# Token phase: TensorE interleaves the patch-embedding fills with the transposes of the previous group's normalised tokens

A Trainium2 kernel in raw Bass, reviewed for correctness before it was run.

## The reference

~~~python
import numpy as np
import jax
import jax.numpy as jnp
def _softmax(x, axis=-1):
    return jax.nn.softmax(x, axis=axis)
def _gelu(x):
    return jax.nn.gelu(x, approximate=True)
def _silu(x):
    return jax.nn.silu(x)
def _sigmoid(x):
    return jax.nn.sigmoid(x)
def _layernorm(x, axis=-1, eps=1e-05):
    m = jnp.mean(x, axis=axis, keepdims=True)
    v = jnp.var(x, axis=axis, keepdims=True)
    return (x - m) / jnp.sqrt(v + eps)
def _scatter_add(tgt, idx, src, axis=0):
    return tgt.at[idx].add(src)
def _segment_sum(src, seg, n):
    return jax.ops.segment_sum(src, seg, n)
kernel_name = 'mk_vit_tower_d1_tok_img512_r4_a7b2cb'
def setup_inputs(seed: int=0):
    np.random.seed(seed)
    _w = jnp.asarray
    def _rec_inputs():
        import jax
        import jax.numpy as jnp
        _rk = jax.random.key(seed)
        x = -0.000190493 + 0.999948 * jax.random.normal(jax.random.fold_in(_rk, 1), (64, 2, 104, 104), jnp.float32)
        return x
    x = _rec_inputs()
    def _L0_tok_setup():
        import jax, jax.numpy as jnp
        import numpy as np
        HP = 4
        PATCH = 8
        EPS = 1e-07
        def _shifts(x):
            h, w = (x.shape[2], x.shape[3])
            pad2 = ((0, 0), (0, 0))
            left_up = jnp.pad(x[:, :, HP:, :w - HP], pad2 + ((0, HP), (HP, 0)))
            right_up = jnp.pad(x[:, :, HP:, HP:], pad2 + ((0, HP), (0, HP)))
            left_down = jnp.pad(x[:, :, :h - HP, :w - HP], pad2 + ((HP, 0), (HP, 0)))
            right_down = jnp.pad(x[:, :, :h - HP, HP:], pad2 + ((HP, 0), (0, HP)))
            return (left_up, right_up, left_down, right_down)
        key = jax.random.key(seed)
        k1, k2, k3, k4 = jax.random.split(key, 4)
        B, C, S = (128, 2, 104)
        embed_dim = 128
        x = jax.random.normal(k1, (B, C, S, S), dtype=jnp.float32)
        gamma = 1.0 + 0.05 * jax.random.normal(k2, (10, S, S), dtype=jnp.float32)
        beta = 0.05 * jax.random.normal(k3, (10, S, S), dtype=jnp.float32)
        W = 0.02 * jax.random.normal(k4, (embed_dim, 10, PATCH, PATCH), dtype=jnp.float32)
        b = jnp.zeros((embed_dim,), dtype=jnp.float32)
        return {'x': x, 'gamma': gamma, 'beta': beta, 'W': W, 'b': b}
    _L0_tok_all = _L0_tok_setup()
    _L0_tok_in = {k: v for k, v in _L0_tok_all.items() if k in ('gamma', 'beta', 'W', 'b')}
    del _L0_tok_all
    def _L0_attn_setup():
        import jax, jax.numpy as jnp
        import numpy as np
        B, S, D = (2, 512, 128)
        H = 8
        G = 4
        LAMBDA_INIT = 0.2
        EPS = 1e-05
        key = jax.random.key(seed)
        ks = jax.random.split(key, 16)
        n = jax.random.normal
        return {'x': n(ks[0], (B, S, D), jnp.float32), 'K1_w': n(ks[1], (D, D), jnp.float32) * 0.02, 'K1_b': n(ks[2], (D,), jnp.float32) * 0.02, 'Q1_w': n(ks[3], (D, D), jnp.float32) * 0.02, 'K2_w': n(ks[4], (D, D), jnp.float32) * 0.02, 'K2_b': n(ks[5], (D,), jnp.float32) * 0.02, 'Q2_w': n(ks[6], (D, D), jnp.float32) * 0.02, 'V_w': n(ks[7], (D, D), jnp.float32) * 0.02, 'lambda_q1': n(ks[8], (H, 1), jnp.float32), 'lambda_k1': n(ks[9], (H, 1), jnp.float32), 'lambda_q2': n(ks[10], (H, 1), jnp.float32), 'lambda_k2': n(ks[11], (H, 1), jnp.float32), 'gn_w': jnp.ones((D,), jnp.float32), 'gn_b': jnp.zeros((D,), jnp.float32), 'out_w': n(ks[12], (D, D), jnp.float32) * 0.02, 'out_b': n(ks[13], (D,), jnp.float32) * 0.02}
    _L0_attn_all = _L0_attn_setup()
    _L0_attn_in = {k: v for k, v in _L0_attn_all.items() if k in ('K1_w', 'K1_b', 'Q1_w', 'K2_w', 'K2_b', 'Q2_w', 'V_w', 'lambda_q1', 'lambda_k1', 'lambda_q2', 'lambda_k2', 'gn_w', 'gn_b', 'out_w', 'out_b')}
    del _L0_attn_all
    def _L0_ffn_setup():
        import jax, jax.numpy as jnp
        import numpy as np
        K = 2
        key = jax.random.key(seed)
        k1, k2, k3, k4 = jax.random.split(key, 4)
        B, L, D, H, E = (8, 256, 128, 256, 16)
        x = jax.random.normal(k1, (B, L, D), dtype=jnp.float32)
        W_gate = jax.random.normal(k2, (D, E), dtype=jnp.float32) * 0.02
        W1 = jax.random.normal(k3, (E, D, H), dtype=jnp.float32) * 0.02
        W2 = jax.random.normal(k4, (E, H, D), dtype=jnp.float32) * 0.02
        return {'x': x, 'W_gate': W_gate, 'W1': W1, 'W2': W2}
    _L0_ffn_all = _L0_ffn_setup()
    _L0_ffn_in = {k: v for k, v in _L0_ffn_all.items() if k in ('W_gate', 'W1', 'W2')}
    del _L0_ffn_all
    return {'x': x, 'L0_tok_gamma': _L0_tok_in['gamma'], 'L0_tok_beta': _L0_tok_in['beta'], 'L0_tok_W': _L0_tok_in['W'], 'L0_tok_b': _L0_tok_in['b'], 'L0_attn_K1_w': _L0_attn_in['K1_w'], 'L0_attn_K1_b': _L0_attn_in['K1_b'], 'L0_attn_Q1_w': _L0_attn_in['Q1_w'], 'L0_attn_K2_w': _L0_attn_in['K2_w'], 'L0_attn_K2_b': _L0_attn_in['K2_b'], 'L0_attn_Q2_w': _L0_attn_in['Q2_w'], 'L0_attn_V_w': _L0_attn_in['V_w'], 'L0_attn_lambda_q1': _L0_attn_in['lambda_q1'], 'L0_attn_lambda_k1': _L0_attn_in['lambda_k1'], 'L0_attn_lambda_q2': _L0_attn_in['lambda_q2'], 'L0_attn_lambda_k2': _L0_attn_in['lambda_k2'], 'L0_attn_gn_w': _L0_attn_in['gn_w'], 'L0_attn_gn_b': _L0_attn_in['gn_b'], 'L0_attn_out_w': _L0_attn_in['out_w'], 'L0_attn_out_b': _L0_attn_in['out_b'], 'L0_ffn_W_gate': _L0_ffn_in['W_gate'], 'L0_ffn_W1': _L0_ffn_in['W1'], 'L0_ffn_W2': _L0_ffn_in['W2']}
def reference(x, L0_tok_gamma, L0_tok_beta, L0_tok_W, L0_tok_b, L0_attn_K1_w, L0_attn_K1_b, L0_attn_Q1_w, L0_attn_K2_w, L0_attn_K2_b, L0_attn_Q2_w, L0_attn_V_w, L0_attn_lambda_q1, L0_attn_lambda_k1, L0_attn_lambda_q2, L0_attn_lambda_k2, L0_attn_gn_w, L0_attn_gn_b, L0_attn_out_w, L0_attn_out_b, L0_ffn_W_gate, L0_ffn_W1, L0_ffn_W2):
    import jax
    import jax.numpy as jnp
    def _L0_tok_ref(x, gamma, beta, W, b):
        import jax, jax.numpy as jnp
        import numpy as np
        HP = 4
        PATCH = 8
        EPS = 1e-07
        def _shifts(x):
            h, w = (x.shape[2], x.shape[3])
            pad2 = ((0, 0), (0, 0))
            left_up = jnp.pad(x[:, :, HP:, :w - HP], pad2 + ((0, HP), (HP, 0)))
            right_up = jnp.pad(x[:, :, HP:, HP:], pad2 + ((0, HP), (0, HP)))
            left_down = jnp.pad(x[:, :, :h - HP, :w - HP], pad2 + ((HP, 0), (HP, 0)))
            right_down = jnp.pad(x[:, :, :h - HP, HP:], pad2 + ((HP, 0), (0, HP)))
            return (left_up, right_up, left_down, right_down)
        lu, ru, ld, rd = _shifts(x)
        concat = jnp.concatenate((x, lu, ru, ld, rd), axis=1)
        mean = jnp.mean(concat, axis=(1, 2, 3), keepdims=True)
        var = jnp.var(concat, axis=(1, 2, 3), keepdims=True)
        normed = (concat - mean) * jax.lax.rsqrt(var + EPS)
        normed = normed * gamma[None] + beta[None]
        y = jax.lax.conv_general_dilated(normed, W, window_strides=(PATCH, PATCH), padding='VALID', dimension_numbers=('NCHW', 'OIHW', 'NCHW'))
        y = y + b[None, :, None, None]
        B, E = (y.shape[0], y.shape[1])
        y = y.reshape(B, E, -1).transpose(0, 2, 1)
        return y
    def _L0_attn_ref(x, K1_w, K1_b, Q1_w, K2_w, K2_b, Q2_w, V_w, lambda_q1, lambda_k1, lambda_q2, lambda_k2, gn_w, gn_b, out_w, out_b):
        import jax, jax.numpy as jnp
        import numpy as np
        B, S, D = (2, 512, 128)
        H = 8
        G = 4
        LAMBDA_INIT = 0.2
        EPS = 1e-05
        b, s, d = x.shape
        hd = d // H
        def heads(t):
            return t.reshape(b, s, H, hd).transpose(0, 2, 1, 3)
        q1 = heads(x @ Q1_w.T)
        k1 = heads(x @ K1_w.T + K1_b)
        q2 = heads(x @ Q2_w.T)
        k2 = heads(x @ K2_w.T + K2_b)
        v = heads(x @ V_w.T)
        scale = hd ** 0.5
        a1 = jax.nn.softmax(jnp.einsum('bhqd,bhkd->bhqk', q1, k1) / scale, axis=-1)
        a2 = jax.nn.softmax(jnp.einsum('bhqd,bhkd->bhqk', q2, k2) / scale, axis=-1)
        lam = jnp.exp(lambda_q1 * lambda_k1) - jnp.exp(lambda_q2 * lambda_k2) + LAMBDA_INIT
        attn = a1 - lam.reshape(1, H, 1, 1) * a2
        o = jnp.einsum('bhqk,bhkd->bhqd', attn, v)
        o = o.transpose(0, 2, 1, 3).reshape(b, s, d)
        xc = o.transpose(0, 2, 1).reshape(b, G, d // G, s)
        mu = xc.mean(axis=(2, 3), keepdims=True)
        var = xc.var(axis=(2, 3), keepdims=True)
        xn = ((xc - mu) * jax.lax.rsqrt(var + EPS)).reshape(b, d, s)
        xn = xn * gn_w[None, :, None] + gn_b[None, :, None]
        y = xn.transpose(0, 2, 1) @ out_w.T + out_b
        return y
    def _L0_ffn_ref(x, W_gate, W1, W2):
        import jax, jax.numpy as jnp
        import numpy as np
        K = 2
        B, L, D = x.shape
        E = W_gate.shape[1]
        xf = x.reshape(-1, D)
        T = xf.shape[0]
        probs = jax.nn.softmax(xf @ W_gate, axis=-1)
        top_g, top_i = jax.lax.top_k(probs, K)
        gates = jnp.zeros((T, E), dtype=x.dtype).at[jnp.arange(T)[:, None], top_i].set(top_g)
        def step(y, params):
            W1e, W2e, ge = params
            h = jax.nn.gelu(xf @ W1e, approximate=False)
            return (y + ge[:, None] * (h @ W2e), None)
        y0 = jnp.zeros((T, D), dtype=x.dtype)
        y, _ = jax.lax.scan(step, y0, (W1, W2, gates.T))
        return y.reshape(B, L, D)
    h = _L0_tok_ref(x, L0_tok_gamma, L0_tok_beta, L0_tok_W, L0_tok_b)
    h = h + _L0_attn_ref(_layernorm(h, axis=-1), L0_attn_K1_w, L0_attn_K1_b, L0_attn_Q1_w, L0_attn_K2_w, L0_attn_K2_b, L0_attn_Q2_w, L0_attn_V_w, L0_attn_lambda_q1, L0_attn_lambda_k1, L0_attn_lambda_q2, L0_attn_lambda_k2, L0_attn_gn_w, L0_attn_gn_b, L0_attn_out_w, L0_attn_out_b)
    h = h + _L0_ffn_ref(_layernorm(h, axis=-1), L0_ffn_W_gate, L0_ffn_W1, L0_ffn_W2)
    return h
_drawn_inputs = setup_inputs
def setup_inputs(seed=0):
    import zlib
    import numpy as np
    out = dict(_drawn_inputs(seed))
    spreads = {'L0_tok_b': (0.0, 0.1), 'L0_attn_gn_w': (1.0, 0.2), 'L0_attn_gn_b': (0.0, 0.1)}
    factors = {'L0_attn_K1_w': 3.548,
     'L0_attn_K1_b': 8.0,
     'L0_attn_Q1_w': 3.614,
     'L0_attn_K2_w': 4.668,
     'L0_attn_K2_b': 8.0,
     'L0_attn_Q2_w': 4.569,
     'L0_ffn_W_gate': 7.171,
     'L0_ffn_W1': 6.777,
     'L0_ffn_W2': 6.561}
    for name, (base, spread) in spreads.items():
        noise = np.random.default_rng([zlib.crc32(name.encode()), seed]).standard_normal(out[name].shape)
        drawn = base * np.exp(spread * noise) if base else spread * noise
        out[name] = jnp.asarray(drawn.astype(out[name].dtype))
    for name, factor in factors.items():
        out[name] = (out[name] * factor).astype(out[name].dtype)
    return out
~~~

## The kernel before

This version passed the check below.

Parts that the change does not touch are left out, as marked.

~~~python
import concourse.bass as bass
from concourse import mybir
from concourse.bass import ds
from contextlib import ExitStack
F32 = mybir.dt.float32
BF16 = mybir.dt.bfloat16
U32 = mybir.dt.uint32
I32 = mybir.dt.int32
ALU = mybir.AluOpType
ACT = mybir.ActivationFunctionType
AX = mybir.AxisListType
B, C, S = 64, 2, 104
PATCH, HALF = 8, 4
NP = S // PATCH
NT = NP * NP
ND = NP + 1
V = 5
D = 128
GB = 8
NG = B // GB
GT = GB * NT
TT = 104
TPG = GT // TT
NTILES = NG * TPG
TOKENS = B * NT
IMG = PATCH * S
DPAD = IMG + S + IMG + HALF
def wait_value(eng, sem, value, met):
    if met is not None and not isinstance(value, int):
        value = eng.snap(eng.to_reg(value))
        eng.wait_ge(met, 1)
    eng.wait_ge(sem, value)
def wait_count(eng, sem, per, b, n, met=None):
    value = per * b + n
    if isinstance(value, int) and value <= 0:
        return
    wait_value(eng, sem, value, met)
# ... lines 38 to 54 left out
def sb_of(nc, ctx, prefix):
    return lambda name, shape, dt=F32: ctx.enter_context(nc.sbuf_tensor(f"{prefix}_{name}", shape, dt))
def ps_of(nc, ctx, prefix):
    return lambda name, shape, dt=F32: ctx.enter_context(nc.psum_tensor(f"{prefix}_{name}", shape, dt))
def sem_of(nc, ctx, prefix):
    return lambda name: ctx.enter_context(nc.semaphore(f"{prefix}_{name}"))
def token_phase(nc, x, gamma, beta, tok_w, tok_b, edge_masks, ident, hid, xt):
    ctx = ExitStack()
    with ctx:
# ... lines 64 to 69 left out
        dia = [sb(f"dia{u}", [128, GB, ND, ND]) for u in range(2)]
        norm = sb("norm", [128, V, GB, NT])
        gam = sb("gam", [128, V, NT])
        bet = xt[:, 0:V * NT].rearrange("p (v n) -> p v n", v=V)
# ... lines 74 to 90 left out
        tshift = sb("tshift", [TT, TPG])
        xl = [sb(f"xl{u}", [TT, 4, D]) for u in range(2)]
        tp = [ps(f"tp{i}", [128, 4, 128]) for i in range(4)]
        stp = ps("stp", [128, 512])
        yp = [ps(f"yp{i}", [128, 512]) for i in range(2)]
        xp = ps("xp", [128, 4, TT])
        s_const = sem("const")
        s_in = [sem("in0"), sem("in1")]
# ... lines 99 to 106 left out
        s_shift = sem("shift")
        s_norm = sem("norm")
        s_gam = sem("gam")
        s_gamp = sem("gamp")
        s_bet = sem("bet")
        s_rep = sem("rep")
        s_bt = sem("bt")
        s_bias = sem("bias")
        s_yp = sem("yp")
        s_y = sem("y")
        s_tvar = sem("tvar")
        s_trstd = sem("trstd")
        s_tshift = sem("tshift")
        s_xl = sem("xl")
        s_xp = sem("xp")
        s_xpe = sem("xpe")
        s_ts = sem("ts")
        s_tmv = sem("tmv")
        s_pix = sem("pix")
        FILLS = 8
        XFILLS = 4
        PIX_LINKS = 6
        GD = 6
        GP = GB - GD
        def gamma_of(eng, u, b):
            out = norm[:, :, b, :].rearrange("p v (a q) -> p v a q", q=NP)
            gm = gam[:, :, :].rearrange("p v (a q) -> p v a q", q=NP)
            eng.tensor_tensor(out[:, 0], pat[u][:, b, :, :], gm[:, 0], ALU.mult)
# ... lines 135 to 139 left out
        def _(sp):
# ... lines 141 to 144 left out
            sp.dma_start(masks[:, :], edge_masks).then_inc(s_const, 16)
            sp.dma_start(ident[0][:, :], ident[1]).then_inc(s_const, 16)
            def load(g, i, u):
                if isinstance(g, int) and g < 2:
                    sp.wait_ge(s_init, 1)
                wait_count(sp, s_cols, 2, g - 2, 2)
                img = x[ds(g * GB, GB)] if not isinstance(g, int) else x[g * GB:(g + 1) * GB]
                for c in range(C):
                    sp.dma_start(raw_p[u][:, c, :], img[:, c].rearrange("b (p i) w -> b p (i w)", i=PATCH))\
                        .then_inc(s_in[u], 16)
                    o = HALF + c * IMG
                    sp.dma_start(raw_d[u][GB:GB * NP, o:o + IMG],
                                 img[:, c, HALF:S - HALF].rearrange("b (p i) w -> p b (i w)", i=PATCH))\
                        .then_inc(s_in[u], 16)
                    o = HALF + c * IMG
                    h = HALF * S
                    sp.dma_start(raw_d[u][0:GB, o + h:o + 2 * h],
                                 img[:, c, 0:HALF].rearrange("b i w -> b (i w)")).then_inc(s_in[u], 16)
                    sp.dma_start(raw_d[u][GB * NP:GB * ND, o:o + h],
                                 img[:, c, S - HALF:S].rearrange("b i w -> b (i w)")).then_inc(s_in[u], 16)
            rounds(sp, NG, 2, 0, load)
        LOADS = 16 * C * 4
        @block.gpsimd
        def _(pool):
            pool.memset(ones[:, :], 1.0 / 128.0)
            pool.memset(half[:, :], -0.5)
            pool.memset(raw_d[0][:, :], 0.0)
            pool.memset(raw_d[1][:, :], 0.0).then_inc(s_init, 1)
            pool.wait_ge(s_const, 96)
            def order(g, i, u):
                wait_value(pool, s_in[u], LOADS * (i + 1), s_const)
                wait_count(pool, s_tp, FILLS, g - 1, 4, met=s_const)
                for c in range(C):
                    ins = pool.tensor_copy(cols_p[:, :, c, :, :],
                                           raw_p[u][:, c, :].rearrange("p (i q j) -> p q i j", i=PATCH, j=PATCH))
                ins.then_inc(s_cols, 1)
                wait_count(pool, s_tp, FILLS, g - 1, FILLS, met=s_const)
                for c in range(C):
                    o = c * IMG
                    pool.tensor_copy(cols_d[:, 0:NP, c, :, :],
                                     raw_d[u][:, o:o + IMG].rearrange("p (i q j) -> p q i j", i=PATCH, j=PATCH))
                    o += S
                    ins = pool.tensor_copy(cols_d[:, NP, c, :, :],
                                           raw_d[u][:, o:o + IMG].rearrange("p (i w) -> p i w", w=S)[:, :, 0:PATCH])
                ins.then_inc(s_cols, 1)
            def image_power(g):
                wait_count(pool, s_var, 1, g, 1)
                wait_count(pool, s_norm, GB, g - 1, GB)
                pool.tensor_tensor(rstd[:, :], var[:, :], half[:, 0:GB], ALU.pow).then_inc(s_rstd, 1)
            def token_power(g):
                wait_count(pool, s_tvar, 1, g, 1)
                pool.tensor_tensor(trstd[:, :], tvar[:, :], half[0:TT, :], ALU.pow).then_inc(s_trstd, 1)
            def times_gamma(g, u):
                wait_count(pool, s_yp, XFILLS, g - 1, XFILLS)
                wait_count(pool, s_norm, GB, g, GB)
                for b in range(GD, GB):
                    gamma_of(pool, u, b).then_inc(s_gamp, 1)
            def body(g, i, u):
                left = NG if not isinstance(g, int) else NG - g
                times_gamma(g, u)
                if left > 2:
                    order(g + 2, i + 1, u)
                if left > 1:
                    image_power(g + 1)
                token_power(g)
            order(0, 0, 0)
            order(1, 0, 1)
            image_power(0)
            rounds(pool, NG, 2, 2, body)
        def fills():
            for k in range(4):
                yield "p", 4 * k, min(4, NP - 4 * k)
            for k in range(4):
                yield "d", 4 * k, min(4, ND - 4 * k)
        @block.tensor
        def _(pe):
            pe.wait_ge(s_const, 96)
            pe.wait_ge(s_init, 1)
            def turn(g):
                for f, (kind, q0, n) in enumerate(fills()):
                    if f in (0, 4):
                        wait_count(pe, s_cols, 2, g, 1 + f // 4)
                    wait_count(pe, s_tpe, FILLS, g, f - 3)
                    cols, rows = (cols_p, GB * NP) if kind == "p" else (cols_d, GB * ND)
                    for q in range(n):
                        ins = pe.transpose(tp[f % 4][:, q, 0:rows],
                                           cols[:, q0 + q, :, :, :].rearrange("p c i j -> p (c i j)"),
                                           ident[0][0:rows, 0:rows])
                    ins.then_inc(s_tp, 1)
            def stats(g):
                wait_count(pe, s_stat, 1, g, 1)
                pe.matmul(stp[:, 0:2 * GB], ones[:, :], mv[:, :, :].rearrange("p b k -> p (b k)"),
                          start=True, stop=True).then_inc(s_statp, 1)
            def embed(g):
                for k in range(XFILLS):
                    wait_count(pe, s_y, XFILLS, g, k - 1)
                    for t in range(4 * k, min(4 * k + 4, TPG)):
                        images = -(-TT * (t + 1) // NT)
                        wait_count(pe, s_gam, GD, g, min(images, GD))
                        if images > GD:
                            wait_count(pe, s_gamp, GP, g, images - GD)
                        for v in range(V):
                            ins = pe.matmul(yp[k % 2][0:TT, (t - 4 * k) * D:(t - 4 * k + 1) * D],
                                            norm[:, v, :, :].rearrange("p b n -> p (b n)")[:, t * TT:(t + 1) * TT],
                                            w[:, v, :], start=v == 0, stop=v == V - 1)
                    ins.then_inc(s_yp, 1)
            def turn_normed(g):
                for k in range(XFILLS):
                    wait_count(pe, s_xl, XFILLS, g, k + 1)
                    wait_count(pe, s_xpe, XFILLS, g, k)
                    for t in range(4 * k, min(4 * k + 4, TPG)):
                        ins = pe.transpose(xp[:, t - 4 * k, :], xl[k % 2][:, t - 4 * k, :], ident[0][0:TT, 0:TT])
                    ins.then_inc(s_xp, 1)
            def body(g, i, u):
                left = NG if not isinstance(g, int) else NG - g
                if not (isinstance(g, int) and g == 0):
                    turn_normed(g - 1)
                embed(g)
                if left > 1:
                    stats(g + 1)
                if left > 2:
                    turn(g + 2)
            for v in range(V):
                ins = pe.matmul(yp[0][:, 0:NT], w[:, v, :], bet[:, v, :], start=v == 0, stop=v == V - 1)
            ins.then_inc(s_bet, 1)
            pe.wait_ge(s_rep, 1)
            for t in range(TPG):
                ins = pe.transpose(tp[t // 4][0:TT, t % 4, :],
                                   norm[:, 0, :, :].rearrange("p b n -> p (b n)")[:, t * TT:(t + 1) * TT],
                                   ident[0][:, :])
            ins.then_inc(s_bt, 1)
            pe.wait_ge(s_bias, 1)
            turn(0)
            turn(1)
            stats(0)
            rounds(pe, NG, 2, 2, body)
            turn_normed(NG - 1)
        @block.scalar
        def _(act):
            act.wait_ge(s_const, 96)
            def evict(g, u):
                wait_count(act, s_gam, GD, g - 2, GD)
                wait_count(act, s_gamp, GP, g - 2, GP)
                for f, (kind, q0, n) in enumerate(fills()):
                    wait_count(act, s_tp, FILLS, g, f + 1)
                    src = tp[f % 4]
                    if kind == "p":
                        ins = act.activation(pat[u][:, :, :, q0:q0 + n].rearrange("p b a q -> p q (b a)"),
                                             src[:, 0:n, 0:GB * NP], ACT.Copy)
                    else:
                        out = dia[u][:, :, :, :].rearrange("p b a q -> p q a b")
                        src = src[:, :, 0:GB * ND].rearrange("p q (a b) -> p q a b", b=GB)
                        lo, hi = q0, q0 + n
                        if lo == 0:
                            act.activation(out[:, 0], src[:, 0], ACT.Copy, scale=masks[:, 0:1])
                            lo = 1
                        if hi == ND:
                            act.activation(out[:, NP], src[:, NP - q0], ACT.Copy, scale=masks[:, 1:2])
                            hi = NP
                        ins = act.activation(out[:, lo:hi], src[:, lo - q0:hi - q0], ACT.Copy)
                    ins.then_inc(s_tpe, 1)
            def normalise(g, u):
                wait_count(act, s_shift, 1, g, 1)
                for b in range(GB):
                    for buf in (pat[u], dia[u]):
                        ins = act.activation(buf[:, b, :, :], buf[:, b, :, :], ACT.Identity,
                                             bias=shift[:, b:b + 1], scale=rstd[:, b:b + 1])
                    ins.then_inc(s_norm, 1)
            def normalise_tokens(g):
                wait_count(act, s_tshift, 1, g, 1)
                for k in range(XFILLS + 1):
                    if k < XFILLS:
                        for t in range(4 * k, min(4 * k + 4, TPG)):
                            ins = act.activation(xl[k % 2][:, t - 4 * k, :],
                                                 hid[:, ds(g * TPG + t, 1), :].rearrange("p o d -> p (o d)"),
                                                 ACT.Identity, bias=tshift[:, t:t + 1], scale=trstd[:, t:t + 1])
                        ins.then_inc(s_xl, 1)
                    if k > 0:
                        wait_count(act, s_xp, XFILLS, g, k)
                        t0, n = 4 * (k - 1), min(4, TPG - 4 * (k - 1))
                        act.activation(xt[:, ds(g * GT + t0 * TT, n * TT)].rearrange("p (t n) -> p t n", n=TT),
                                       xp[:, 0:n, :], ACT.Copy).then_inc(s_xpe, 1)
            def body(g, i, u):
                left = NG if not isinstance(g, int) else NG - g
                if not (isinstance(g, int) and g == 0):
                    normalise_tokens(g - 1)
                if left > 1:
                    normalise(g + 1, 1 - u)
                if left > 2:
                    evict(g + 2, u)
            evict(0, 0)
            evict(1, 1)
            normalise(0, 0)
            rounds(act, NG, 2, 2, body)
            normalise_tokens(NG - 1)
        @block.vector
        def _(dve):
            dve.wait_ge(s_const, 96)
            def pixel_stats(g, u, images):
                wait_count(dve, s_tpe, FILLS, g, FILLS, met=s_const)
                for b in images:
                    dve.bn_stats(st[:, b, 0, :], pat[u][:, b, :, :].rearrange("p a q -> p (a q)"))
                    for v, (r, c) in enumerate(((1, 0), (1, 1), (0, 0), (0, 1))):
                        ins = dve.bn_stats(st[:, b, v + 1, :], dia[u][:, b, r:r + NP, c:c + NP])
                return ins
            def pixel_sums(ins, link):
                link(ins, met=s_const)
                for b in range(GB):
                    ins = dve.bn_aggr(mv[:, b, :], st[:, b, :, :].rearrange("p v k -> p (v k)"))
                link(ins)
                link(dve.tensor_tensor(mm[:, :], mv[:, :, 0], mv[:, :, 0], ALU.mult))
                dve.tensor_tensor(mv[:, :, 1], mv[:, :, 1], mm[:, :], ALU.add).then_inc(s_stat, 1)
            def pixel_var(g, link):
                wait_count(dve, s_statp, 1, g, 1)
                link(dve.tensor_copy(ms[:, :, :].rearrange("p b k -> p (b k)"), stp[:, 0:2 * GB]))
                link(dve.tensor_tensor(mm[:, :], ms[:, :, 0], ms[:, :, 0], ALU.mult))
                link(dve.tensor_tensor(mm[:, :], ms[:, :, 1], mm[:, :], ALU.subtract))
                dve.tensor_scalar(var[:, :], mm[:, :], 0.0, 1e-7, ALU.max, ALU.add).then_inc(s_var, 1)
            def pixel_shift(g):
                wait_count(dve, s_rstd, 1, g, 1)
                dve.scalar_tensor_tensor(out=shift[:, :], in0=ms[:, :, 0], scalar=-1.0, in1=rstd[:, :],
                                         op0=ALU.mult, op1=ALU.mult).then_inc(s_shift, 1)
            def times_gamma(g, u, images):
                wait_count(dve, s_yp, XFILLS, g - 1, XFILLS)
                for b in images:
                    wait_count(dve, s_norm, GB, g, b + 1)
                    gamma_of(dve, u, b).then_inc(s_gam, 1)
            def put(g, k):
                if k < XFILLS:
                    n = min(4, TPG - 4 * k)
                    wait_count(dve, s_yp, XFILLS, g, k + 1)
                    dve.tensor_tensor(hid[:, ds(g * TPG + 4 * k, n), :],
                                      yp[k % 2][0:TT, 0:n * D].rearrange("p (t d) -> p t d", d=D),
                                      bias13[:, 4 * k:4 * k + n, :], ALU.add).then_inc(s_y, 1)
                if 0 < k <= XFILLS:
                    wait_count(dve, s_y, XFILLS, g, k, met=s_const)
                    for t in range(4 * (k - 1), min(4 * k, TPG)):
                        row = hid[:, ds(g * TPG + t, 1), :].rearrange("p o d -> p (o d)")
                        ins = dve.bn_stats(tst[:, t, :], row)
                    ins.then_inc(s_ts, 1)
                if 1 < k:
                    wait_count(dve, s_ts, XFILLS, g, k - 1, met=s_const)
                    for t in range(4 * (k - 2), min(4 * (k - 1), TPG)):
                        ins = dve.bn_aggr(tmv[:, t, :], tst[:, t, :])
                if k == XFILLS + 1:
                    ins.then_inc(s_tmv, 1)
                    wait_count(dve, s_tmv, 1, g, 1)
# ... lines 392 to 396 left out
            def body(g, i, u):
                more = not (isinstance(g, int) and g + 1 >= NG)
                pix = Chain(dve, s_pix, PIX_LINKS, g + 1)
                times_gamma(g, u, range(2))
                if not (isinstance(g, int) and g == 0):
                    token_shift(g - 1)
                times_gamma(g, u, range(2, GD))
                put(g, 0)
                if more:
# ... lines 406 to 418 left out
            dve.wait_ge(s_bet, 1)
            dve.tensor_copy(norm[:, 0, :, :], yp[0][:, 0:NT].unsqueeze(1).broadcast_to([128, GB, NT])).then_inc(s_rep, 1)
            dve.wait_ge(s_bt, 1)
            for k in range(XFILLS):
                n = min(4, TPG - 4 * k)
                ins = dve.tensor_tensor(bias13[:, 4 * k:4 * k + n, :], tp[k][0:TT, 0:n, :],
                                        bias[:, :].unsqueeze(1).broadcast_to([TT, n, D]), ALU.add)
# ... lines 426 to 430 left out
            pixel_shift(0)
            rounds(dve, NG, 2, 2, body)
            token_shift(NG - 1)
H = 8
HD = D // H
HP = H // 2
A = 2
KA, KB = 128, NT - 128
KBP = 64
ODD = KA + KBP
TAILS = ((0, 2, 4), (1, 3, 5), (6, 7))
SLOTS = H + len(TAILS)
UNIT = 3
STEPS = -(-SLOTS // UNIT)
FLIPS = -(-SLOTS // 2)
PVS = HP + 1
def slots_of(j):
    return range(UNIT * j, min(UNIT * j + UNIT, SLOTS))
def attention_phase(nc, proj_w, k_bias, head_mask, lam_in, ident, xt):
    ctx = ExitStack()
    with ctx:
# ... lines 452 to 492 left out
        UNITS = A * STEPS
        LINKS = 3 * STEPS
# ... lines 495 to 500 left out
        CONST = 16 * 4
        @block.gpsimd
        def _(pool):
# ... lines 504 to 529 left out
            def body(b, i, u):
                if not (isinstance(b, int) and b + 2 >= B):
                    fetch(b + 2, u)
                    spread(b + 2, u)
# ... lines 534 to 541 left out
        def _(pe):
# ... lines 543 to 572 left out
            def turn(b, j):
                done = min(SLOTS, UNIT * (j + 1))
                for k in range(FLIPS):
                    if not UNIT * j < min(2 * k + 2, SLOTS) <= done:
                        continue
                    wait_count(pe, s_comb, STEPS, b, j + 1)
                    wait_count(pe, s_te, FLIPS, b, k - 1)
                    for c, col in enumerate((0, KA, ODD + KB)[:3 if 2 * k + 1 < SLOTS else 2]):
                        ins = pe.transpose(bt[k % 2][:, c * 128:(c + 1) * 128], att[:, k, col:col + 128], ident[0][:, :])
                    ins.then_inc(s_t, 1)
            def weigh(b, u, g):
# ... lines 584 to 607 left out
            def body(b, i, u):
                left = B if not isinstance(b, int) else B - b
                past = not (isinstance(b, int) and b == 0)
                score(b, u, 2)
                if past:
# ... lines 613 to 645 left out
        def _(act):
# ... lines 647 to 679 left out
            def evict(b, ks):
                for k in ks:
                    wait_count(act, s_t, FLIPS, b, k + 1)
                    wait_count(act, s_pv, PVS, b - 1, min(k, HP) + 1)
                    n = 3 * 128 if 2 * k + 1 < SLOTS else 2 * 128
                    act.activation(flip[:, k, :, :].rearrange("p c q -> p (c q)")[:, 0:n], bt[k % 2][:, 0:n], ACT.Copy).then_inc(s_te, 1)
            def body(b, i, u):
                left = B if not isinstance(b, int) else B - b
                exps(b, 1)
                if not (isinstance(b, int) and b == 0):
                    evict(b - 1, (4, 5))
                exps(b, 2)
# ... lines 692 to 714 left out
        def _(dve):
# ... lines 716 to 749 left out
            def body(b, i, u):
                more = not (isinstance(b, int) and b + 1 >= B)
                chain = Chain(dve, s_dve, LINKS, b)
                for j in range(STEPS):
# ... lines 754 to 756 left out
                    elif more:
                        reduce(b + 1, j + 2 - STEPS)
                    if j == 1 and not (isinstance(b, int) and b == 0):
                        put(b - 1)
                chain.end()
# ... lines 762 to 765 left out
E = 16
K = 2
F = 256
ROW = D + 1
PT = 128
CAP = TOKENS + PT
MTILES = (K * TOKENS + E * (PT - 1)) // PT
XROWS = E * CAP + PT
NOWHERE = 1 << 20
def routing_phase(nc, gn, group_mean, out_w, out_b, gate_w, iotas, prefix, w12, ident, hid, xt, gates, table,
                  weights, xd):
    ctx = ExitStack()
    with ctx:
# ... lines 779 to 828 left out
        cy = [ps(f"cy{i}", [128, 512]) for i in range(2)]
        xp = [ps(f"xp{i}", [128, 4, TT]) for i in range(2)]
        lg = ps("lg", [128, TPG, E])
        pf = ps("pf", [128, 2, TPG * E])
# ... lines 833 to 847 left out
        s_x2b = sem("x2b")
        s_xp = sem("xp")
        s_xpe = sem("xpe")
        s_lg = sem("lg")
        s_sub = sem("sub")
# ... lines 853 to 863 left out
        PROJ_LINKS, GATE_LINKS = 11, 13 + TPG
        XF = 4
# ... lines 866 to 880 left out
        CONST = 160
        @block.gpsimd
        def _(pool):
# ... lines 884 to 902 left out
            def body(g, i, u):
                more = not (isinstance(g, int) and g + 1 >= NG)
                past = not (isinstance(g, int) and g == 0)
                if past:
                    send(g - 1, 1 - u, range(0, 4))
# ... lines 908 to 914 left out
            image_power(0)
            rounds(pool, NG, 2, 2, body)
            send(NG - 1, 1, range(TPG))
            for u in range(2):
                pool.wait_ge(s_sc[u], 16 * K * TPG * NG // 2)
        @block.tensor
        def _(pe):
# ... lines 922 to 926 left out
            def project(g, u, ks):
                for k in ks:
                    wait_count(pe, s_h, XF, g, k - 1)
                    for t in range(4 * k, min(4 * k + 4, TPG)):
                        wait_count(pe, s_xn, GB, g, -(-TT * (t + 1) // NT))
                        ins = pe.matmul(cy[k % 2][0:TT, (t - 4 * k) * D:(t - 4 * k + 1) * D],
# ... lines 933 to 935 left out
            def turn(g, u):
                for k in range(XF):
                    wait_count(pe, s_x2, XF, g, k + 1)
                    wait_count(pe, s_xpe, XF, g, k - 1)
                    for t in range(4 * k, min(4 * k + 4, TPG)):
                        ins = pe.transpose(xp[k % 2][:, t - 4 * k, :], rows[u][:, t, 0, 0:D], ident[0][0:TT, 0:TT])
                    ins.then_inc(s_xp, 1)
            def logits(g):
                wait_count(pe, s_sub, 1, g - 1, 1)
                for t in range(TPG):
                    wait_count(pe, s_xpe, XF, g, t // 4 + 1)
                    ins = pe.matmul(lg[0:TT, t, :], x2t[:, t, :], gw[:, :], start=True, stop=True)
                ins.then_inc(s_lg, 1)
# ... lines 949 to 955 left out
            def body(g, i, u):
                more = not (isinstance(g, int) and g + 1 >= NG)
                turn(g, u)
                logits(g)
# ... lines 960 to 965 left out
            project(0, 0, range(XF))
            rounds(pe, NG, 2, 2, body)
        @block.scalar
        def _(act):
# ... lines 970 to 976 left out
            def body(g, i, u):
                wait_count(act, s_lg, 1, g - 1, 1)
                for k in range(XF):
                    n = min(4, TPG - 4 * k)
                    wait_count(act, s_xp, XF, g, k + 1)
                    act.activation(x2t[:, 4 * k:4 * k + n, :], xp[k % 2][:, 0:n, :], ACT.Copy).then_inc(s_xpe, 1)
                wait_count(act, s_sub, 1, g, 1)
                act.activation(prob[:, :, :], logit[:, :, :], ACT.Exp).then_inc(s_exp, 1)
                if not (isinstance(g, int) and g + 1 >= NG):
                    normalise(g + 1, 1 - u)
                for k in range(XF):
                    n = min(4, TPG - 4 * k)
                    act.activation(rows[u][:, 4 * k:4 * k + n, 1, 0:D], rows[u][:, 4 * k:4 * k + n, 0, 0:D], ACT.Copy)\
                        .then_inc(s_x2b, 1)
            normalise(0, 0)
            rounds(act, NG, 2, 2, body)
        @block.vector
        def _(dve):
# ... lines 995 to 1018 left out
            def residual(g, link):
# ... lines 1020 to 1023 left out
                for k in range(XF + 2):
                    if k < XF:
                        n = min(4, TPG - 4 * k)
                        wait_count(dve, s_cy, XF, g, k + 1)
                        tiles = hid[:, ds(g * TPG + 4 * k, n), :]
                        dve.tensor_tensor(tiles, cy[k % 2][0:TT, 0:n * D].rearrange("p (t d) -> p t d", d=D), tiles,
                                          ALU.add).then_inc(s_h, 1)
                    if 0 < k <= XF:
                        wait_count(dve, s_h, XF, g, k, met=s_const)
                        for t in range(4 * (k - 1), min(4 * k, TPG)):
                            row = hid[:, ds(g * TPG + t, 1), :].rearrange("p o d -> p (o d)")
                            ins = dve.bn_stats(tst[:, t, :], row)
                        ins.then_inc(s_ts, 1)
                    if 1 < k:
                        wait_count(dve, s_ts, XF, g, k - 1, met=s_const)
                        for t in range(4 * (k - 2), min(4 * (k - 1), TPG)):
                            ins = dve.bn_aggr(tmv[:, t, :], tst[:, t, :])
                link(ins)
                dve.tensor_scalar(tvar[:, :], tmv[:, :, 1], 1e-5, None, ALU.add).then_inc(s_tvar, 1)
            def normalise(g, i, u, link):
                wait_count(dve, s_trstd, 1, g, 1)
                if isinstance(g, int):
                    if g >= 2:
                        dve.wait_ge(s_sc[u], 16 * K * TPG * (g // 2))
# ... lines 1048 to 1095 left out
            def body(g, i, u):
                more = not (isinstance(g, int) and g + 1 >= NG)
                proj, gate = Chain(dve, s_proj, PROJ_LINKS, g + 1), Chain(dve, s_gate, GATE_LINKS, g)
                if more:
# ... lines 1100 to 1118 left out
            proj.end()
            rounds(dve, NG, 2, 2, body)
            n = [0]
            def link(ins):
# ... lines 1123 to 1140 left out
            link(dve.tensor_reduce(tab[:, :], past[:, :, :], AX.X, ALU.add))
            link(dve.tensor_scalar(table[0:1, 1, :], tab[:, :], float(E - 1), None, ALU.min))
            link(dve.tensor_tensor(past[:, :, :], past[:, :, :], skip[:, :].unsqueeze(1).broadcast_to([1, MTILES, E]),
                                   ALU.mult))
            link(dve.tensor_reduce(tab[:, :], past[:, :, :], AX.X, ALU.add))
            link(dve.scalar_tensor_tensor(out=tab[:, :], in0=tile_no[:, :], scalar=float(PT), in1=tab[:, :],
                                          op0=ALU.mult, op1=ALU.add))
            link(dve.tensor_scalar(table[0:1, 0, :], tab[:, :], float(E * CAP), None, ALU.min))
def expert_phase(nc, weights, ident, table, xd, yd):
    ctx = ExitStack()
    with ctx:
        sb, ps, sem = sb_of(nc, ctx, "e"), ps_of(nc, ctx, "e"), sem_of(nc, ctx, "e")
        R = 8
        YR = 4
        HR = 4
# ... lines 1156 to 1161 left out
        hp = [ps(f"hp{u}", [128, 512]) for u in range(HR)]
        yp = [ps(f"yp{u}", [128, 512]) for u in range(2)]
        s_go = sem("go")
        go = sb("go", [128, 1])
# ... lines 1166 to 1170 left out
        s_act = sem("act")
        s_yp = sem("yp")
        s_ys = sem("ys")
        s_out = [sem(f"out{u}") for u in range(R)]
# ... lines 1175 to 1183 left out
        def ahead(t, i, u, n):
            if isinstance(t, int) and t + n >= MTILES:
                return None
            return t + n, i + (u + n) // R, (u + n) % R
        @block.sync
        def _(sp):
            def load(t, i, u):
                row = sp.value_load(table[0:1, 0, ds(t, 1)], min_val=0, max_val=E * CAP)
                if not (isinstance(t, int) and t < R):
                    sp.wait_ge(s_out[u], i * 16)
                sp.dma_start(xin[u][:, :], xd[ds(row, PT), :]).then_inc(s_in[u], 16)
            tiles(sp, load)
        @block.tensor
        def _(pe):
            def flip(t, i, u):
                pe.wait_ge(s_in[u], i * 16 + 16)
                pe.transpose(tp[u % 2][:, 0:PT], xin[u][:, 0:D], ident[0][:, :]).then_inc(s_tp, 1)
            def up(t, i, u):
                v = u % 2
# ... lines 1203 to 1208 left out
            def down(t, i, u):
# ... lines 1210 to 1212 left out
                for f in range(2):
                    ins = pe.matmul(yp[v][:, 0:D], act1[u % HR][:, f, :],
                                    wc[u % HR][:, F + f * D:F + (f + 1) * D], start=f == 0, stop=f == 1)
                ins.then_inc(s_yp, 1)
            def body(t, i, u):
                if nxt := ahead(t, i, u, 3):
# ... lines 1219 to 1229 left out
        def _(act):
# ... lines 1231 to 1234 left out
            def gelu(t, i, u):
                wait_count(act, s_hp, 1, t, 1)
                wait_count(act, s_yp, 1, t, 1 - HR)
                act.activation(act1[u % HR][:, :, :].rearrange("p f n -> p (f n)"), hp[u % HR][:, 0:2 * PT], ACT.Gelu)\
                    .then_inc(s_act, 1)
# ... lines 1240 to 1251 left out
        def _(dve):
# ... lines 1253 to 1255 left out
            def body(t, i, u):
                if nxt := ahead(t, i, u, 3):
                    stage(*nxt)
                wait_count(dve, s_yp, 1, t, 1)
                if not (isinstance(t, int) and t < YR):
                    dve.wait_ge(s_out[(u + YR) % R], (i + (u >= YR)) * 16)
                dve.tensor_copy(ys[u % YR][:, :], yp[u % 2][:, 0:D]).then_inc(s_ys, 1)
            stage(0, 0, 0)
            stage(1, 0, 1)
# ... lines 1265 to 1278 left out
def combine_phase(nc, hid, gates, yd, out):
    ctx = ExitStack()
    with ctx:
        sb, sem = sb_of(nc, ctx, "c"), sem_of(nc, ctx, "c")
        N = 4
# ... lines 1284 to 1292 left out
        ROUNDS = NTILES // N
# ... lines 1294 to 1300 left out
        def _(dve):
            def body(r, i, u):
                dve.wait_ge(s_in[u], i * 16 + 16)
                if isinstance(r, int):
                    if i > 0:
                        dve.wait_ge(s_out[u], 16 * i)
# ... lines 1307 to 1326 left out
def vit_tower_kernel(nc, x, gamma, beta, tok_w, tok_b, edge_masks, ident_in, proj_w, k_bias, head_mask, lam, gn, group_mean, out_w, out_b, gate_w, iota_e, region, dest, tile_no, prefix,
                     w12, out):
    xd = nc.dram_tensor("routed_rows", [XROWS, ROW], F32, kind="Internal").ap()
    yd = nc.dram_tensor("expert_rows", [K * TOKENS, D], F32, kind="Internal").ap()
    ctx = ExitStack()
    with ctx:
        sb = sb_of(nc, ctx, "k")
        hid = sb("hid", [TT, NTILES, D])
        ident = (sb("ident", [128, 128]), ident_in)
        gates = sb("gates", [TT, NTILES, K])
        table = sb("table", [1, 2, MTILES], I32)
        xt = sb("xt", [128, TOKENS])
        token_phase(nc, x, gamma, beta, tok_w, tok_b, edge_masks, ident, hid, xt)
        attention_phase(nc, proj_w, k_bias, head_mask, lam, ident, xt)
        weights = sb("weights", [128, E, 2 * F])
        routing_phase(nc, gn, group_mean, out_w, out_b, gate_w, (iota_e, region, dest, tile_no), prefix,
                      w12, ident, hid, xt, gates, table, weights, xd)
        expert_phase(nc, weights, ident, table, xd, yd)
        combine_phase(nc, hid, gates, yd, out)
def kernel(**inputs):
# ... lines 1347 to 1355 left out
    heads = (part[:, None] // HD == _np.arange(H)[None]).astype(_np.float32)
    head = _np.zeros((128, SLOTS), int)
    head[:, :H] = _np.arange(H)
    for i, hs in enumerate(TAILS):
# ... lines 1360 to 1389 left out
    for name, v in laid.items():
        v = _np.ascontiguousarray(v)
        arrays[f"in_{name}_dram"] = v
        args[name] = nc.dram_tensor(f"in_{name}_dram", v.shape, _mybir.dt.from_np(v.dtype), kind="ExternalInput").ap()
    args["out"] = nc.dram_tensor("out_0_dram", (B, NT, D), _mybir.dt.float32, kind="ExternalOutput").ap()
# ... lines 1395 to 1398 left out
~~~

## The change

In the token phase, TensorE used to transpose all four fills of group g-1's normalised tokens before it began the embedding matmuls of group g. The change gives `embed` and `turn_normed` a fill index `k` and alternates them, embedding first. The four embedding fills then fill the time in which ScalarE normalises rows and empties the single `xp` bank, and VectorE gets its first `yp` bank sooner. The semaphores and their counts stay the same, and the last group's transposes are drained in a loop after `rounds`.

~~~diff
--- before.py
+++ after.py
@@ -234,33 +234,32 @@
             def stats(g):
                 wait_count(pe, s_stat, 1, g, 1)
                 pe.matmul(stp[:, 0:2 * GB], ones[:, :], mv[:, :, :].rearrange("p b k -> p (b k)"),
                           start=True, stop=True).then_inc(s_statp, 1)
-            def embed(g):
-                for k in range(XFILLS):
-                    wait_count(pe, s_y, XFILLS, g, k - 1)
-                    for t in range(4 * k, min(4 * k + 4, TPG)):
-                        images = -(-TT * (t + 1) // NT)
-                        wait_count(pe, s_gam, GD, g, min(images, GD))
-                        if images > GD:
-                            wait_count(pe, s_gamp, GP, g, images - GD)
-                        for v in range(V):
-                            ins = pe.matmul(yp[k % 2][0:TT, (t - 4 * k) * D:(t - 4 * k + 1) * D],
-                                            norm[:, v, :, :].rearrange("p b n -> p (b n)")[:, t * TT:(t + 1) * TT],
-                                            w[:, v, :], start=v == 0, stop=v == V - 1)
-                    ins.then_inc(s_yp, 1)
-            def turn_normed(g):
-                for k in range(XFILLS):
-                    wait_count(pe, s_xl, XFILLS, g, k + 1)
-                    wait_count(pe, s_xpe, XFILLS, g, k)
-                    for t in range(4 * k, min(4 * k + 4, TPG)):
-                        ins = pe.transpose(xp[:, t - 4 * k, :], xl[k % 2][:, t - 4 * k, :], ident[0][0:TT, 0:TT])
-                    ins.then_inc(s_xp, 1)
+            def embed(g, k):
+                wait_count(pe, s_y, XFILLS, g, k - 1)
+                for t in range(4 * k, min(4 * k + 4, TPG)):
+                    images = -(-TT * (t + 1) // NT)
+                    wait_count(pe, s_gam, GD, g, min(images, GD))
+                    if images > GD:
+                        wait_count(pe, s_gamp, GP, g, images - GD)
+                    for v in range(V):
+                        ins = pe.matmul(yp[k % 2][0:TT, (t - 4 * k) * D:(t - 4 * k + 1) * D],
+                                        norm[:, v, :, :].rearrange("p b n -> p (b n)")[:, t * TT:(t + 1) * TT],
+                                        w[:, v, :], start=v == 0, stop=v == V - 1)
+                ins.then_inc(s_yp, 1)
+            def turn_normed(g, k):
+                wait_count(pe, s_xl, XFILLS, g, k + 1)
+                wait_count(pe, s_xpe, XFILLS, g, k)
+                for t in range(4 * k, min(4 * k + 4, TPG)):
+                    ins = pe.transpose(xp[:, t - 4 * k, :], xl[k % 2][:, t - 4 * k, :], ident[0][0:TT, 0:TT])
+                ins.then_inc(s_xp, 1)
             def body(g, i, u):
                 left = NG if not isinstance(g, int) else NG - g
-                if not (isinstance(g, int) and g == 0):
-                    turn_normed(g - 1)
-                embed(g)
+                for k in range(XFILLS):
+                    embed(g, k)
+                    if not (isinstance(g, int) and g == 0):
+                        turn_normed(g - 1, k)
                 if left > 1:
                     stats(g + 1)
                 if left > 2:
                     turn(g + 2)
@@ -277,9 +276,10 @@
             turn(0)
             turn(1)
             stats(0)
             rounds(pe, NG, 2, 2, body)
-            turn_normed(NG - 1)
+            for k in range(XFILLS):
+                turn_normed(NG - 1, k)
         @block.scalar
         def _(act):
             act.wait_ge(s_const, 96)
             def evict(g, u):
~~~

## The check

The check is the build for the chip, then a run in the instruction-level simulator with its race detector on. The run must end, and the outputs must be finite and agree with the reference within bounds. The ways it can end:

A. it passes
B. a data race: two accesses to the same memory (SBUF, PSUM or DRAM) that nothing orders, a PSUM bank conflict among them
C. a semaphore race: a wait that different increments can meet, or an increment or clear that is not ordered with a wait and can change what the wait sees
D. deadlock or hang: instructions wait on each other for ever, whether the build finds the cycle, the simulator stops, or the run times out
E. NaN or inf turns up in an output or on the way
F. wrong values: finite, but they differ from the reference by more than the check allows
G. a read of memory that was never written or still holds another tile's data, or an access out of bounds
H. the build refuses the kernel: no space, an operand or instruction that the hardware rules do not allow, or a check of the builder such as low-precision accumulation
I. the chip stops the program with an error

## The review, before the run

**Counts.** There are `NG`=8 groups, `TPG`=13 tiles and four fills of 4, 4, 4 and 1 tiles. `s_yp`, `s_xl`, `s_xp` and `s_xpe` still rise by four per group, and the closing loop supplies `turn_normed(7, k)`. All wait formulas are unchanged.

**Deadlock.** The new order is E(g,0) T(g-1,0) E(g,1) T(g-1,1) and so on.
- E(g,0) reaches `images`=3, so it needs `s_gam` at 6g+3. VectorE gives that after `token_shift(g-1)`, which waits only for Pool's `token_power(g-1)`.
- E(g,2) needs `put(g,0)`, hence E(g,0). E(g,3) needs `put(g,1)`, hence E(g,1). Both come earlier on TensorE.
- T(g-1,k) needs xl fill k and the eviction of fill k-1, hence T(g-1,k-1).
- ScalarE's `normalise(g)` belongs to its previous body, so E(g,0) does not wait on ScalarE's current body.
- No cycle found.

**PSUM.** `tp` takes four banks, `stp` one, `yp` two and `xp` one, eight in all. The fp32 transposes go to `xp`, so their flags cannot disturb an open group in `yp`. `yp[k % 2]` is protected by `wait_count(pe, s_y, XFILLS, g, k - 1)` and `xp` by `wait_count(pe, s_xpe, XFILLS, g, k)`. Safe.

**xl.** ScalarE writes fill k only after `wait_count(act, s_xp, XFILLS, g, k)` in its previous trip, which covers fill k-2. Safe.

**norm, pat, dia, mv, shift, rstd.** Their waits (`s_yp`, `s_gam`, `s_gamp`, `s_statp`, `s_norm`) do not depend on where `turn_normed` stands. Safe. Shapes, dtypes and arithmetic are unchanged.

**trstd and tshift.** These deserve the least trust.
- `tshift` is one buffer. The visible uses of `trstd` carry no buffer index, so it is one buffer too.
- ScalarE reads both in `bias=tshift[:, t:t + 1], scale=trstd[:, t:t + 1]`.
- Pool overwrites `trstd` in `token_power(g)` after only `wait_count(pool, s_tvar, 1, g, 1)`. It never waits on `s_xl`.
- The old protection was indirect. `turn_normed(g - 1)` waited for all four `s_xl` counts, and `embed(g)` came after it. From there it ran `s_yp`, `put(g, 5)`, `s_tvar`, Pool.
- Now E(g,3) precedes T(g-1,3). The last embedding fill follows only T(g-1,2), which saw `s_xl` at 4(g-1)+3. The read of tile 12, the only tile of fill 3, is no longer covered.

For g = 1 to 6 another path remains. Pool runs `image_power(g + 1)` before `token_power(g)`. It waits for `s_var`, hence `s_statp`, hence `stats(g + 1)`, which TensorE issues after T(g-1,3). `token_shift(g)` then follows `s_trstd`.

For g = 7, `left` is 1, so `stats` and `image_power` are both skipped.
- Pool does `times_gamma(7)` and then `token_power(7)`, which waits for `s_tvar` ≥ 8.
- That comes from `put(7, 5)`, which rests on `s_yp` = 32 from E(7,3).
- E(7,3) follows T(6,2), which waited for `s_xl` ≥ 27 and `s_xpe` ≥ 26.
- ScalarE's activation for t=12 of group 6 comes just after the eviction that sets `s_xpe` to 26, and it raises `s_xl` to 28.
- Only T(6,3) waits for 28. After it TensorE has only `turn_normed(7, k)`, which itself depends on `token_power(7)`.

So ScalarE's read of `trstd[:, 12]` and Pool's write of `trstd` are unordered. The closing `token_shift(NG - 1)` on VectorE likewise overwrites `tshift[:, 12]` against the same activation, unless a left-out line of `token_shift` waits on `s_xl`. Its sibling `pixel_shift` has no such wait.

In time the read should come well before the write, because five matmuls, an addition and statistics lie between. Values would then agree with the reference. A detector that follows semaphore order should still report the pair.

Chances: A 17%, B 74%, C 2%, D 4%, E 0.5%, F 1%, G 0.5%, H 0.5%, I 0.5%.

Forecast: B.

## The result

The version failed with a data race.

~~~text
RaceCondition: Single-core race (core 0)
WRITE(t_trstd) without proper synchronization with prior op READ(t_trstd) which is Activation instruction #325, but this WRITE is only synchronized with Activation instructions through #324.
Prior Instruction I-2086 : ACT Activation out=[dt.float32@t_xl1_set:[[512, 104], [1, 128]]] in=[dt.float32@k_hid_set+11520:[[13312, 104], [1, 128]], dt.float32@t_tshift_set+12:[[13, 104], [1, 1]], dt.float32@t_trstd_set+12:[[13, 104], [1, 1]], 0] func=ActivationFunctionType.Identity  update:S[t_xl]++1
Current Instruction I-390 :  PL TensorTensor wait:S[t_tvar]>=8 out=[dt.float32@t_trstd_set:[[13, 104], [1, 13]]] in=[dt.float32@t_tvar_set:[[13, 104], [1, 13]], dt.float32@t_half_set:[[13, 104], [1, 13]]] op=AluOpType.pow  update:S[t_trstd]++1
~~~

## The repair

A later version passed the same check. Against the failing version:

~~~diff
--- before.py
+++ after.py
@@ -187,18 +187,19 @@
                     ins = pool.tensor_copy(cols_d[:, NP, c, :, :],
                                            raw_d[u][:, o:o + IMG].rearrange("p (i w) -> p i w", w=S)[:, :, 0:PATCH])
                 ins.then_inc(s_cols, 1)
             def image_power(g):
                 wait_count(pool, s_var, 1, g, 1)
                 wait_count(pool, s_norm, GB, g - 1, GB)
                 pool.tensor_tensor(rstd[:, :], var[:, :], half[:, 0:GB], ALU.pow).then_inc(s_rstd, 1)
             def token_power(g):
                 wait_count(pool, s_tvar, 1, g, 1)
+                wait_count(pool, s_xl, XFILLS, g - 1, XFILLS)
                 pool.tensor_tensor(trstd[:, :], tvar[:, :], half[0:TT, :], ALU.pow).then_inc(s_trstd, 1)
             def times_gamma(g, u):
                 wait_count(pool, s_yp, XFILLS, g - 1, XFILLS)
                 wait_count(pool, s_norm, GB, g, GB)
                 for b in range(GD, GB):
                     gamma_of(pool, u, b).then_inc(s_gamp, 1)
             def body(g, i, u):
                 left = NG if not isinstance(g, int) else NG - g
                 times_gamma(g, u)
~~~

## Why

The fault is a write-after-read race on `trstd`, in the last group only. `trstd` shows no buffer index, and one buffer serves every group. Pool writes it in `token_power`, and ScalarE reads it in `bias=tshift[:, t:t + 1], scale=trstd[:, t:t + 1]`.

**Which trips the tool names.** The Pool instruction waits `S[t_tvar]>=8`, and `wait_count(pool, s_tvar, 1, g, 1)` gives g+1, so g = 7. The ScalarE instruction reads `k_hid_set+11520`. One tile is 128 elements, so this is tile 90 = 6·13 + 12: group 6, t = 12. The offsets `+12` into `t_tshift_set` and `t_trstd_set` agree. So does the output `t_xl1_set`, because fill 3 goes to `xl[k % 2]` with k = 3.

**How Pool is ordered against ScalarE.** In `token_power(7)` Pool waits only for `s_tvar` to reach 8; its waits just before, in `times_gamma(7)` on `s_yp` for group 6 and on `s_norm`, do not cover the read. VectorE raises `s_tvar`, in lines left out, at the end of the statistics of group 7, which rest on `s_yp` = 32 from `embed(7, 3)`. In the new body TensorE issues `embed(7, 3)` after `turn_normed(6, 2)` and before `turn_normed(6, 3)`.

`turn_normed(6, 2)` waited for `s_xl` ≥ 4·6+3 = 27 and `s_xpe` ≥ 4·6+2 = 26. In `normalise_tokens(6)`, the trip k = 2 writes fill 2 and then evicts fill 1, which raises `s_xpe` to 26. The next activation is fill 3's only tile, t = 12, which raises `s_xl` to 28. This matches the message: synchronised "through #324", while the read is #325. That #324 is this eviction follows from code order; the tool does not print it.

**Why the old order passed.** `turn_normed(g - 1)` ran whole before `embed(g)`. `embed(7)` therefore came after a wait for `s_xl` ≥ 28, and Pool inherited that order through `s_yp` and `s_tvar`.

**Why only group 7.** For g = 1 to 6, Pool runs `image_power(g + 1)` before `token_power(g)`. It waits for `s_var`, hence for `s_statp` from `stats(g + 1)`, which TensorE issues after `turn_normed(g - 1, 3)`. For g = 7, `left` is 1, and both `stats` and `image_power` drop out.

**The repair.** Its single added line is `wait_count(pool, s_xl, XFILLS, g - 1, XFILLS)` in `token_power`, a wait for 4g. For g = 7 that is 28, exactly the increment of the reported read. For g = 0 the value is 0 and `wait_count` returns without a wait.

This is a cure. The writer now waits for the completion of the last reader, whatever order TensorE takes. It adds no cycle: fill 3 of group g-1 needs `s_xp` only up to `turn_normed(g - 1, 1)`. TensorE reaches that after `embed(g, 1)`, whose inputs come before Pool's `token_power(g)`. The interleaving on TensorE is kept, and the version passed.

**Not settled.** The run shows one report. Whether `tshift` was a second race is not shown, because the body of `token_shift` lies in lines left out. If it waits for `s_trstd`, as `pixel_shift` waits for `s_rstd`, the new Pool wait orders `tshift` too; the pass fits this.

## On a chip

Possibly, but with a wide margin: the engines run independently and synchronise only through semaphores (the Trainium skill, "Trainium Architecture — The Big Picture"), so a late ScalarE read would scale tile 12 of group 6 with group 7's factor and give finite wrong values. By the code the read has no wait after the eviction before it, while Pool's write, itself the power, needs five matmuls, an addition and statistics first, so only a long hold-up of ScalarE would do harm. No chip run is shown.

## The review in hindsight

The review was right, down to the group, the tile and the semaphore values. The deciding step was to look past the buffers that TensorE itself touches and ask what orders Pool's write of `trstd`: "It never waits on `s_xl`. The old protection was indirect." It then took the groups apart, found the remaining path through `stats(g + 1)` for g = 1 to 6, and saw that it vanishes for g = 7 where `left` is 1.

One small flaw: in the deadlock part it says that `token_shift(g-1)` "waits only for Pool's `token_power(g-1)`", although that body is left out. It hedged the same point later, for `tshift`.

## What to carry to other kernels

When work is reordered on one engine, list the buffers whose reuse is protected only through that engine's old order, including buffers that it never touches. For each single-buffered operand, look for a direct wait by the writer on the last reader's semaphore. Check the first and last trips apart, because a skipped stage there can remove the only remaining path. A likely gap in time is no order: the detector follows semaphores.
